# A change to a kernel

A Trainium2 kernel in raw Bass. Each change is traced through the code before it is run; then its result is given, and at the end why.

## The inputs

From the reference program:

~~~python
kernel_name = 'mk_prb_d2_jaxref_r8_95a273'
~~~

The reference program's inputs, by name, type and shape:

~~~text
L0_attn_x: float32 [2, 1024, 256]
L0_attn_W_rvk: float32 [768, 256]
L0_attn_W_out: float32 [256, 256]
L0_attn_time_decay: float32 [256]
L0_attn_time_first: float32 [256]
L0_ffn_Wr: float32 [256, 4]
L0_ffn_br: float32 [4]
L0_ffn_Wg: float32 [4, 256, 1024]
L0_ffn_Wu: float32 [4, 256, 1024]
L0_ffn_Wd: float32 [4, 1024, 256]
L1_attn_block_values: float32 [128, 64, 64, 16]
L1_attn_cols: int32 [128]
L1_attn_rows: int32 [128]
L1_ffn_weight: float32 [256, 256]
L1_ffn_rram_variation: float32 [256, 256]
~~~

## The kernel

This version passes the check below. Parts that the changes do not touch are left out, as marked.

~~~python
from contextlib import ExitStack
import numpy as np
import concourse.bass as bass
from concourse import mybir
F32 = mybir.dt.float32
I32 = mybir.dt.int32
F32R = mybir.dt.float32r
ALU = mybir.AluOpType
ACT = mybir.ActivationFunctionType
AX = mybir.AxisListType
ds = bass.ds
P = 128
BATCH, SEQ, C = 2, 1024, 256
NT = BATCH * SEQ // P
KC = C // P
NE, FF = 4, 1024
KF = FF // P
MT = NT + NE - 1
LOADS = MT + 2
QT = 512
ROUNDS = BATCH * SEQ // QT
NBLK, BS, KS = 128, 64, 16
NROW = SEQ // BS
TAPS = KS // 2
XW = C + KS
SUPERS = 4
MACROS = 2 * SUPERS
BW = KS * BS // 2
MW = 2 * BW
TRASH = MACROS * TAPS * 2
RING = 4
TH_X, TH_W, SC_W = 0.33, 0.2, 0.6
# ... lines 33 to 35 left out
STATE = 5
RP = 6
# ... lines 38 to 40 left out
def build(nc, x, w_rvk, w_out, decay, first, w_r, b_r, w_g, w_u, w_d, blocks, cols, rows, w_t, rram, out):
    x_v = x.rearrange("(i p) c -> p i c", p=P)
    out_v = out.rearrange("(i p) c -> p i c", p=P)
    slots_x = nc.dram_tensor("slots_x", (LOADS * P, C), F32).ap()
    slots_y = nc.dram_tensor("slots_y", (MT * P, C), F32).ap()
    with ExitStack() as ctx:
        place = {}
        def sb(name, shape, dt=F32):
            place[name] = -(-nc.sbuf_base // 32) * 32
            return ctx.enter_context(nc.sbuf_tensor(name, shape, dt))
        def over(name, base, first_col, cols_):
            return nc.alloc_sbuf_tensor_at(name, [P, cols_], F32R, offset=place[base] + 4 * first_col)[:, :]
# ... lines 53 to 58 left out
        assert 2 * per_r == per_e and ROUNDS == 4
        big = sb("big", [P, NE * per_e + per_r + STATE * (QT + 1) + 2 * QT])
        up_at, down_at = KC * FF, 2 * KC * FF
        kvr_loop = big[:, (NE - 1) * per_e:NE * per_e + per_r].rearrange("p (j c a t) -> p j c a t",
                                                                       j=ROUNDS - 1, c=KC, a=3)
        kvr0 = sb("kvr0", [P, 1, KC, 3, QT])
        at = 0
        def part(cols_):
# ... lines 67 to 69 left out
            return big[:, at - cols_:at]
        xc = part(NT * XW).rearrange("p (b i u) -> p b i u", b=BATCH, i=NROW // 2)
        yg_at = at
        yg = part(NT * C).rearrange("p (i c) -> p i c", i=NT)
        tr = sb("tr", [P, KC, NT * P])
        acc_cols = MACROS * MW
        acc = sb("acc", [P, acc_cols + MW])
        x_in = big[:, 0:NT * C].rearrange("p (i c) -> p i c", i=NT)
        xn = big[:, per_e:per_e + NT * C].rearrange("p (i c) -> p i c", i=NT)
        acc_runs = acc[:, :].rearrange("p (g o) -> p g o", o=BS)
        acc_slots = acc[:, 0:acc_cols].rearrange("p (g w) -> p g w", g=MACROS)
        ring = sb("ring", [P, RING, BW])
        w2 = [w.rearrange("p (h j m) -> p h j m", h=2, j=TAPS)
              for w in (kvr0[:, :, :, :, :].rearrange("p a c q t -> p (a c q t)")[:, 0:2 * MW],
                        ring[:, :, :].rearrange("p n w -> p (n w)"), acc[:, 0:2 * MW], acc[:, 2 * MW:4 * MW])]
        spare = part(MW).rearrange("p (h j o) -> p h j o", h=2, j=TAPS)
        halved = part(2 * MW).rearrange("p (h j q o) -> p h j q o", h=2, j=TAPS, q=2)
        wk = big[:, NE * per_e:]
        opq = wk[:, per_r:per_r + STATE * (QT + 1)].rearrange("p (a t) -> p a t", a=STATE)
        o0 = per_r + STATE * (QT + 1)
        b1, b2 = (wk[:, o0 + n * QT:o0 + (n + 1) * QT] for n in range(2))
# ... lines 91 to 98 left out
        th = sb("th", [P, 2, 512])
# ... lines 100 to 105 left out
        wrvk_sb = big[:, w_at:w_at + KC * 3 * C].rearrange("p (k c) -> p k c", k=KC)
        wr_sb = sb("wr_sb", [P, KC, NE])
        br_sb = sb("br_sb", [P, NE])
        dec = sb("dec", [P, KC])
        wv = sb("wv", [P, KC])
        uv = sb("uv", [P, KC])
        carry = sb("carry", [P, KC, ROUNDS + 2, STATE])
# ... lines 113 to 125 stand in the diff
        cols_i = sb("cols_i", [P, NBLK], I32)
        rc_i = sb("rc_i", [P, 2], I32)
        slot_i = sb("slot_i", [P, NBLK], I32)
        spill = sb("spill", [P, NBLK])
        lower = sb("lower", [P, 1])
        rp_i = sb("rp_i", [P, 2], I32)
        cp_i = sb("cp_i", [P, NBLK], I32)
        own_half = sb("own_half", [P, NBLK])
# ... lines 134 to 136 left out
        pos_i = sb("pos_i", [P, NT], I32)
        eid_i = sb("eid_i", [P, LOADS], I32)
        used_i = sb("used_i", [P, 1], I32)
        top_w = sb("top_w", [P, NT])
        stats = sb("stats", [P, NT, 6])
        mv = sb("mv", [P, NT, 2])
        ve = sb("ve", [P, NT])
        eps = sb("eps", [P, 1])
# ... lines 145 to 151 stand in the diff
        e2 = 2 * per_e
        x_hi = over("x_hi", "tr", 0, NT * P * KC).rearrange("p (k n) -> p k n", k=KC)
        x_lo = over("x_lo", "big", e2, NT * P * KC).rearrange("p (k n) -> p k n", k=KC)
        w_hi = over("w_hi", "big", e2 + NT * P * KC, KC * 3 * C).rearrange("p (k c) -> p k c", k=KC)
        w_lo = over("w_lo", "big", w_at, KC * 3 * C).rearrange("p (k c) -> p k c", k=KC)
        wr_2 = over("wr_2", "big", e2 + NT * P * KC + KC * 3 * C, KC * 2 * NE).rearrange("p (k e) -> p k e", k=KC)
        assert NT * P * KC + KC * 3 * C + KC * 2 * NE <= per_e
# ... lines 159 to 174 stand in the diff
        key = b2[:, 128:256]
        odd = key
        same = b2[:, 256:384]
        tmp = b2[:, 384:512]
# ... lines 179 to 184 left out
        keyc, seenc, firstc, fidx, gid, rowf, colf = (sm[:, n:n + 1] for n in range(7))
        pg = [bank("pg0"), bank("pg1")]
        pu = [bank("pu0"), bank("pu1")]
        pt = [bank("pt0"), bank("pt1")]
# ... lines 189 to 195 stand in the diff
        s_x = [sem(f"s_x{n}") for n in range(4)]
        s_c = sem("s_c")
        s_az = sem("s_az")
        s_wr = sem("s_wr")
# ... lines 200 to 203 left out
        s_k = sem("s_k")
# ... lines 205 to 208 left out
        s_w2 = sem("s_w2")
        s_xo = sem("s_xo")
        s_tp = sem("s_tp")
        s_ta = sem("s_ta")
        s_tv = sem("s_tv")
        s_wh = sem("s_wh")
        s_wl = sem("s_wl")
        s_lg = sem("s_lg")
        s_sub = sem("s_sub")
        s_el = sem("s_el")
        s_oh = sem("s_oh")
        s_cn = sem("s_cn")
        s_pi = sem("s_pi")
        s_pos = sem("s_pos")
# ... lines 223 to 270 left out
        s_sd2 = sem("s_sd2")
        s_sm = sem("s_sm")
        s_ws = [sem(f"s_ws{n}") for n in range(SUPERS)]
        s_sp = sem("s_sp")
# ... lines 275 to 287 stand in the diff
            def step(eng, ins):
                ins.then_inc(s, 1)
                count[0] += 1
                eng.wait_ge(s, count[0])
# ... lines 292 to 295 left out
        TAIL = LOOP + ROUND_TILES * (ROUNDS - 1)
        MAYBE = MT - 2
        LATE_LOADS = TAIL + 1
        def rest(eng, tile_, finish):
            used = eng.value_load(used_i[0:1, 0:1], min_val=NT, max_val=MT)
# ... lines 301 to 309 left out
        def skip_counts(eng, pairs_):
            for s_, now, _ in pairs_:
                eng.wait_ge(s_, now)
            for s_, _, more in pairs_:
                eng.sem_inc(s_, more)
        @block.sync
        def _(sp):
            def load_x(n):
# ... lines 318 to 326 stand in the diff
            sp.dma_start(rows_i[:, :], rows.partition_broadcast(P)).then_inc(s_c, 16)
            sp.dma_start(cols_i[:, :], cols.partition_broadcast(P)).then_inc(s_c, 16)
            sp.dma_start(rc_i[:, 0:1], rows.unsqueeze(1)).then_inc(s_c, 16)
            sp.dma_start(rc_i[:, 1:2], cols.unsqueeze(1)).then_inc(s_c, 16)
            sp.wait_ge(s_k, 1)
            sp.dma_start(slots_x.rearrange("(i p) c -> p i c", p=P),
                         zero.unsqueeze(1).to_broadcast([P, LOADS, C])).then_inc(s_zf, 16)
            sp.dma_start(slots_y[MAYBE * P:MT * P, :].rearrange("(i p) c -> p i c", p=P),
                         zero.unsqueeze(1).to_broadcast([P, MT - MAYBE, C])).then_inc(s_zf, 16)
            def load_part(e, part_):
                w = big[:, e * per_e:(e + 1) * per_e]
# ... lines 338 to 341 left out
            def load_chunk(e, part_, q):
                w = big[:, e * per_e:(e + 1) * per_e]
# ... lines 344 to 350 left out
                sp.dma_start(to, from_).then_inc(s_we[e], 16)
            def expert_here(e):
                sp.wait_ge(s_we[e], 16 * (CHUNKS if e else 3))
# ... lines 354 to 361 stand in the diff
            sp.wait_ge(s_sc, 16 * NT)
            sp.dma_start(xs[:, :], slots_x[0:P, :]).then_inc(s_xs, 16)
            full = NBLK // RING
# ... lines 365 to 378 left out
            sp.wait_ge(s_rv, RP * ROUNDS)
# ... lines 380 to 386 left out
            sp.wait_ge(s_wk, UNIT * KC * (ROUNDS - 1))
# ... lines 388 to 416 left out
        def _(g):
            step = stepper(s_k)
            step(g, g.memset(zero, 0.0))
            step(g, g.memset(eps[:, :], EPS))
            step(g, g.memset(ones[:, :], 1.0))
            step(g, g.memset(ident[:, :], 0.0))
            step(g, g.memset(lower[0:64, :], 0.0))
            step(g, g.memset(lower[64:128, :], 1.0))
            step(g, g.affine_select(out=ident[:, :], in_=ident[:, :], compare_op=ALU.not_equal, fill=1.0,
                                    base=0, pattern=[[-1, P]], channel_multiplier=1))
            step(g, g.affine_select(out=before[:, :], in_=ones[:, :], compare_op=ALU.is_gt, fill=0.0,
                                    base=0, pattern=[[1, P]], channel_multiplier=-1))
            step(g, g.affine_select(out=after, in_=ones[:, :], compare_op=ALU.is_gt, fill=0.0,
                                    base=0, pattern=[[-1, P]], channel_multiplier=1))
            step(g, g.iota(iota, pattern=[[1, P]], base=0, channel_multiplier=0,
                           allow_small_or_imprecise_dtypes=True))
            step(g, g.iota(iota_r, pattern=[[-1, P]], base=P, channel_multiplier=0,
                           allow_small_or_imprecise_dtypes=True))
            step(g, g.iota(starts[:, :], pattern=[[P, NT]], base=0, channel_multiplier=0,
# ... lines 436 to 448 stand in the diff
            for i in range(NT):
# ... lines 450 to 456 stand in the diff
                if not first_add:
                    g.wait_ge(s_ba, n)
                a = acc_runs[:, ds(slot, TAPS, 2), :]
                g.tensor_tensor(a, a, ring[:, place, :].rearrange("p (j o) -> p j o", j=TAPS), ALU.add)\
# ... lines 461 to 471 left out
            for i in range(NT):
                if i == 4:
                    g.memset(xc[:, :, :, 0:KS - 1], 0.0).then_inc(s_zz, 1)
                g.indirect_dma_start(out=yg[:, i, :], out_offset=None, in_=slots_y,
                                     in_offset=bass.IndirectOffsetOnAxis(ap=pos_i[:, i:i + 1], axis=0))\
                    .then_inc(s_gy[i // 4], 16)
        @block.scalar
        def _(a):
# ... lines 480 to 486 stand in the diff
                a.activation(ve[:, 4 * m:4 * m + 4], mv[:, 4 * m:4 * m + 4, 1], ACT.Sqrt, bias=eps[:, 0:1])\
                    .then_inc(s_sd, 1)
            def normal(m):
                a.wait_ge(s_rs, m + 1)
                for i in range(4 * m, 4 * m + 4):
                    a.activation(xn[:, i, :], x_in[:, i, :], ACT.Identity, bias=nmr[:, i:i + 1],
# ... lines 493 to 515 stand in the diff
            a.activation(wv[:, :], dec[:, :], ACT.Exp).then_inc(s_cu, 1)
            def piece(j, p, src):
                c, kind = p // 3, p % 3
                a.wait_ge(s_rv, RP * j + p + 1)
                dst = (kvr_loop[:, j - 1] if j else kvr0[:, 0])[:, c, kind, :]
                if kind == 2:
                    a.activation(dst, src[:, :], ACT.Tanh, scale=0.5).then_inc(s_re, 1)
                else:
                    a.activation(dst, src[:, :], ACT.Copy).then_inc(s_re, 1)
            def exps(n, c):
                a.wait_ge(s_wk, UNIT * n + 3)
                a.activation(b2, b1, ACT.Relu).then_inc(s_ex, 1)
                a.activation(b3, b1, ACT.Relu, scale=-1.0).then_inc(s_ex, 1)
# ... lines 529 to 533 left out
            def scaled(n, c):
                a.wait_ge(s_wk, UNIT * n + 6)
                a.activation(fade, opq[:, 3, 1:QT + 1], ACT.Copy, scale=cab[:, 1, c:c + 1]).then_inc(s_ex, 1)
            def load_slot_tile(s):
                a.dma_start(xs[:, :], slots_x[ds(s * P, P), :]).then_inc(s_xs, 16)
            def slot_tile_out(s, par):
                a.wait_ge(s_xt, s + 1)
                a.activation(xs_t[:, par, :, :], py[:, C:C + KC * P].rearrange("p (k n) -> p k n", k=KC), ACT.Copy)\
                    .then_inc(s_xe, 1)
                load_slot_tile(s + 1)
            def half_t(s, f):
                a.wait_ge(s_tr, 2 * s + f + 1)
                a.activation(h_t[:, 4 * f:4 * f + 4, :], pt[0][:, :].rearrange("p (k n) -> p k n", k=4), ACT.Copy)\
                    .then_inc(s_ht, 1)
            def tanh(s, f):
                a.wait_ge(s_gu, 2 * s + f + 1)
                a.activation(th[:, f, :], pg[f][:, :], ACT.Tanh, scale=0.5).then_inc(s_th, 1)
            def y_out(s, par, reuse):
                a.wait_ge(s_y, s + 1)
                a.wait_ge(s_ys[par], reuse + 16)
                a.activation(y_sb[:, par, :], py[:, 0:C], ACT.Copy).then_inc(s_ye, 1)
# ... lines 555 to 571 left out
            for q in range(RP * ROUNDS):
                if q == SOFTMAX_AT:
                    a.wait_ge(s_sub, 1)
                    a.activation(ex, lg, ACT.Exp).then_inc(s_el, 1)
                if q == EXPS_AT:
# ... lines 577 to 582 left out
                piece(q // RP, q % RP, ring_banks[q % 5])
            slot_tile_out(0, 0)
            def all_tiles(unit):
                tile(0, 0, unit((1, 1)), first_tile=True)
                tile(1, 1, late=unit((1, 1)), stored=0)
                with a.Fori(0, ROUNDS - 1) as it:
# ... lines 589 to 593 left out
                for s in range(TAIL, MAYBE):
                    if s == LATE_LOADS:
                        a.wait_ge(s_wk, UNIT * 2 * ROUNDS)
# ... lines 597 to 602 left out
            a.wait_ge(s_pos, 1)
            e9 = a.value_load(eid_i[0:1, E3_TILE:E3_TILE + 1], min_val=0, max_val=NE - 1)
            with a.If(e9 > NE - 2):
                exps(1, 1)
                scaled(1, 1)
                with a.Fori(1, ROUNDS) as j:
# ... lines 609 to 634 left out
            for i in range(NT):
                a.wait_ge(s_qt, i + 1)
                a.activation(xqt_r[:, :, col_of(i):col_of(i) + P],
                             four[i % 2][:, 0:KC * P].rearrange("p (k n) -> p k n", k=KC), ACT.Copy).then_inc(s_qe, 1)
# ... lines 639 to 656 stand in the diff
                w0 = (2 - kind) * C + c * P
                parts = [(w, src, k) for k in range(KC) for w, src in ((w_hi, x_hi), (w_lo, x_hi), (w_hi, x_lo))]
                for n, (w, src, k) in enumerate(parts):
                    mm = t.matmul(dst[:, :], w[:, k, w0:w0 + P], src[:, k, j * QT:(j + 1) * QT],
                                  start=(n == 0), stop=(n == len(parts) - 1))
                mm.then_inc(s_rv, 1)
            def logits(m):
                t.wait_ge(s_ta, 2 * m + 2)
                t.wait_ge(s_tv, 2 * m + 2)
                for i in range(4 * m, 4 * m + 4):
                    for q, (src, k) in enumerate((src, k) for src in (x_hi, x_lo) for k in range(KC)):
                        mm = t.matmul(py[:, 2 * NE * i:2 * NE * i + 2 * NE], src[:, k, col_of(i):col_of(i) + P],
                                      wr_2[:, k, :], start=(q == 0), stop=(q == 2 * KC - 1))
                mm.then_inc(s_lg, 1)
            def pieces(q0, q1):
# ... lines 672 to 708 stand in the diff
                        mm = t.matmul(dst[:, :], xs_t[:, par, k, :],
                                      big[:, ds(e * per_e + (w_at + k * FF + 512 * f), 512)],
                                      start=(k == 0), stop=(k == KC - 1))
                mm.then_inc(s_gu, 1)
            def turn_h(s, f, first_half=False):
# ... lines 714 to 716 left out
                for k in range(4):
                    q = 4 * f + k
                    mm = t.transpose(pt[0][:, k * P:(k + 1) * P], h[:, q * P:(q + 1) * P], ident[:, :])
                mm.then_inc(s_tr, 1)
            def turn_slots(s, py_free=None):
# ... lines 722 to 724 left out
                for k in range(KC):
                    mm = t.transpose(py[:, C + k * P:C + (k + 1) * P], xs[:, k * P:(k + 1) * P], ident[:, :])
                mm.then_inc(s_xt, 1)
            def down(s, after_turn=0):
                e = t.value_load(eid_i[0:1, ds(s, 1)], min_val=0, max_val=NE - 1)
# ... lines 730 to 732 left out
                for k in range(KF):
                    mm = t.matmul(py[:, 0:C], h_t[:, k, :], big[:, ds(e * per_e + (down_at + k * C), C)],
                                  start=(k == 0), stop=(k == KF - 1))
                mm.then_inc(s_y, 1)
            def tile(s, par, first_tile=False, py_free=None):
                e = t.value_load(eid_i[0:1, ds(s, 1)], min_val=0, max_val=NE - 1)
# ... lines 739 to 749 left out
                if first_tile:
                    t.wait_ge(s_re, RP * ROUNDS)
# ... lines 752 to 754 left out
            t.wait_ge(s_pos, 1)
            t.wait_ge(s_cv, 1)
            t.wait_ge(s_re, RP * ROUNDS)
# ... lines 758 to 760 left out
            with t.Fori(0, ROUNDS - 1) as it:
# ... lines 762 to 773 left out
            t.wait_ge(s_wk, UNIT * 2 * ROUNDS)
            def attend(i):
                t.matmul(eight[i // 2][:, C * (i % 2):C * (i % 2) + C], ident[:, :], x1[:, i, :],
                         start=True, stop=False)
                for k in range(KC):
                    mm = t.matmul(eight[i // 2][:, C * (i % 2):C * (i % 2) + C], tr[:, k, col_of(i):col_of(i) + P], wout_sb[:, k, :],
                                  start=False, stop=(k == KC - 1))
                mm.then_inc(s_at, 1)
# ... lines 782 to 787 left out
            def dense(i):
# ... lines 789 to 791 left out
                dst = four[2 + i % 2][:, 0:C]
                parts = [(k, w) for k in range(KC) for w in (wt_hi, wt_lo)]
                for n, (k, w) in enumerate(parts):
                    mm = t.matmul(dst, xqt_r[:, k, col_of(i):col_of(i) + P],
                                  w[:, k, :], start=(n == 0), stop=(n == 2 * KC - 1))
                mm.then_inc(s_f, 1)
            t.wait_ge(s_zz, 1)
            t.wait_ge(s_ba, NBLK)
            for b in range(BATCH):
# ... lines 801 to 803 left out
                for s in range(SUPERS):
                    t.wait_ge(s_ws[s], 64)
                    c = t.value_load(scol_i[0:1, s:s + 1], min_val=0, max_val=NROW // 2 - 1)
                    for tap in range(KS):
                        mm = t.matmul(eight[SUPERS * b + s][:, 0:C], w2[s][:, tap % 2, tap // 2, :],
                                      xc[:, b, ds(c, 1), tap:tap + C].rearrange("p a u -> p (a u)"),
                                      start=(tap == 0), stop=(tap == KS - 1))
                    mm.then_inc(s_z1, 1)
            many = t.value_load(pairs_i[0:1, 0:1], min_val=0, max_val=NBLK)
            with t.If(many > SUPERS):
                t.wait_ge(s_za, 2 * SUPERS)
                t.sem_inc(s_sp, 1)
                with t.Fori(0, NBLK) as n:
                    c = t.value_load(cp_i[0:1, ds(n, 1)], min_val=0, max_val=NROW // 2 - 1)
                    t.wait_ge(s_sm, n * 2 + 2)
                    t.wait_ge(s_sv, n + 1)
                    for tap in range(KS):
                        mm = t.matmul(pt[0][:, :].rearrange("p (b u) -> p b u", b=BATCH),
# ... lines 822 to 824 left out
                    mm.then_inc(s_sp, 1)
            t.wait_ge(s_w1, 1)
            t.wait_ge(s_za, SUPERS)
            for i in range(NT):
                t.wait_ge(s_xq, i // 8 + 1)
# ... lines 830 to 837 stand in the diff
            dense(NT - 1)
        @block.vector
        def _(v):
            step = stepper(s_p)
            def moments(m):
                own = range(4 * m, 4 * m + 4)
                v.wait_ge(s_x[m], 16)
                for i in own:
                    ins = v.bn_stats(stats[:, i, :], x_in[:, i, :])
                step(v, ins)
                for i in own:
                    ins = v.bn_aggr(mv[:, i, :], stats[:, i, :])
                ins.then_inc(s_ve, 1)
            def scales(m):
                own = slice(4 * m, 4 * m + 4)
                v.wait_ge(s_sd, m + 1)
                step(v, v.reciprocal(rstd[:, own], ve[:, own]))
                v.scalar_tensor_tensor(out=nmr[:, own], in0=mv[:, own, 0], scalar=-1.0, in1=rstd[:, own],
                                       op0=ALU.mult, op1=ALU.mult).then_inc(s_rs, 1)
            def low(n):
# ... lines 858 to 893 stand in the diff
            step(v, v.scalar_tensor_tensor(out=key, in0=slot_i[:, :], scalar=float(NROW), in1=cp_i[:, :],
                                           op0=ALU.mult, op1=ALU.add))
            step(v, v.scalar_tensor_tensor(out=keyc, in0=rp_i[:, 0:1], scalar=float(NROW), in1=rp_i[:, 1:2],
                                           op0=ALU.mult, op1=ALU.add))
            step(v, v.tensor_copy(sm[:, 5:7], rp_i[:, :]))
# ... lines 899 to 927 stand in the diff
            step(v, v.scalar_tensor_tensor(out=spill[:, :], in0=tmp, scalar=float(2 * TAPS), in1=odd,
                                           op0=ALU.mult, op1=ALU.add))
            step(v, v.tensor_copy(rows_i[:, :], slot_i[:, :]))
            step(v, v.tensor_tensor(tmp, same, after, ALU.mult))
            step(v, v.tensor_reduce(seenc, tmp, AX.X, ALU.add))
            step(v, v.tensor_scalar(firstc, seenc, 0.0, None, ALU.is_equal))
            v.tensor_scalar(first_b, ones[:, :], firstc, None, ALU.mult).then_inc(s_fb, 1)
            step(v, v.tensor_tensor(tmp, same, iota_r, ALU.mult))
            step(v, v.tensor_reduce(fidx, tmp, AX.X, ALU.max))
            step(v, v.tensor_scalar(fidx, fidx, -1.0, float(P), ALU.mult, ALU.add))
            step(v, v.tensor_scalar(same, iota, fidx, None, ALU.is_equal))
            v.wait_ge(s_gp, 1)
            step(v, v.tensor_tensor(tmp, same, py[:, 256:384], ALU.mult))
            step(v, v.tensor_reduce(gid, tmp, AX.X, ALU.add))
            step(v, v.tensor_scalar(gid_d, ident[:, :], gid, None, ALU.mult))
            step(v, v.tensor_scalar(row_b, ones[:, :], rowf, None, ALU.mult))
            step(v, v.tensor_scalar(col_b, ones[:, :], colf, None, ALU.mult))
            v.tensor_scalar(sel, iota[:, 0:MACROS], gid, firstc, ALU.is_equal, ALU.mult).then_inc(s_gd, 1)
            v.wait_ge(s_gt, 1)
            step(v, v.scalar_tensor_tensor(out=tmp, in0=py[:, 256:384], scalar=float(4 * TAPS), in1=spill[:, :],
                                           op0=ALU.mult, op1=ALU.add))
            step(v, v.tensor_scalar(slot_i[:, :], tmp, float(TRASH), None, ALU.min))
            step(v, v.tensor_scalar(tmp, odd, lower[:, 0:1], None, ALU.is_equal))
            step(v, v.scalar_tensor_tensor(out=spill[:, :], in0=py[:, 256:384], scalar=float(SUPERS), in1=tmp,
                                           op0=ALU.is_ge, op1=ALU.mult))
            step(v, v.tensor_copy(srow_i[:, :], py[:, 384:384 + MACROS]))
            step(v, v.tensor_copy(scol_i[:, :], py[:, 400:400 + MACROS]))
            v.tensor_copy(pairs_i[:, :], py[:, 416:417]).then_inc(s_cv, 1)
# ... lines 956 to 962 stand in the diff
            step(v, v.tensor_scalar(wv[:, :], wv[:, :], -1.0, None, ALU.mult))
            step(v, v.tensor_tensor(hs[:, 0, :], wv[:, :], uv[:, :], ALU.add))
            v.tensor_scalar(hs[:, 1, :], hs[:, 0, :], 0.0, None, ALU.min).then_inc(s_hs, 1)
            v.wait_ge(s_hs, 1)
            v.tensor_scalar(hs[:, 0, :], hs[:, 0, :], -1.0, 0.0, ALU.mult, ALU.min).then_inc(s_hs, 1)
            def wkv(n, j, c, part_, j_static=False):
                kvr = kvr0 if j_static else kvr_loop
                jr = 0 if j_static else j - 1
                kk, vv, tt = (kvr[:, ds(jr, 1), c, q, :].rearrange("p a t -> p (a t)") for q in range(3))
# ... lines 972 to 975 left out
                w_b = wv[:, c:c + 1].to_broadcast([P, QT])
# ... lines 977 to 980 left out
                pieces = RP * j + 3 * c
                steps = [
                    lambda: v.tensor_copy(opq[:, :, 0:1], carry[:, c, ds(j, 1), :].rearrange("p a q -> p q a")),
                    lambda: scan(o_new, w_b, kk, opq[:, 0, 0:1], ALU.add, ALU.max),
                    lambda: stt(out=b1, in0=o_old, scalar=wv[:, c:c + 1], in1=kk, op0=ALU.add, op1=ALU.subtract),
                    lambda: tt_(add_new, up_new, vv, ALU.mult),
                    lambda: scan(qs_new, up_old, fade, opq[:, 2, 0:1], ALU.add, ALU.mult),
                    lambda: scan(ps_new, add_old, fade, opq[:, 1, 0:1], ALU.add, ALU.mult),
                    lambda: stt(out=b1, in0=qs_new, scalar=ca, in1=gain, op0=ALU.mult, op1=ALU.add),
                    lambda: v.reciprocal(b1, b1),
                    lambda: v.tensor_copy(carry[:, c, ds(j + 2, 1), :].rearrange("p a q -> p q a"),
                                          opq[:, :, QT:QT + 1]),
                    lambda: stt(out=fade, in0=ps_new, scalar=ca, in1=fade, op0=ALU.mult, op1=ALU.add),
                    lambda: stt(out=fade, in0=tt, scalar=1.0, in1=fade, op0=ALU.add, op1=ALU.mult),
                    lambda: stt(out=tr[:, c, ds(j * QT, QT)], in0=fade, scalar=0.5, in1=b1, op0=ALU.mult, op1=ALU.mult),
                ]
                assert len(steps) == UNIT
                waits = {1: [(s_re, pieces + 1)],
                         3: [(s_re, pieces + 2), (s_ex, EXPS * n + 3)],
# ... lines 1000 to 1002 left out
                         10: [(s_re, pieces + 3)],
                         11: [(s_rv, RP * j + RP)]}
# ... lines 1005 to 1009 left out
            def act_half(s, f):
                v.wait_ge(s_th, 2 * s + f + 1)
                v.scalar_tensor_tensor(out=th[:, f, :], in0=th[:, f, :], scalar=1.0, in1=pu[f][:, :],
                                       op0=ALU.add, op1=ALU.mult).then_inc(s_ha, 1)
                v.wait_ge(s_ha, 2 * s + f + 1)
                v.scalar_tensor_tensor(out=h[:, 512 * f:512 * f + 512], in0=pg[f][:, :], scalar=0.5,
                                       in1=th[:, f, :], op0=ALU.mult, op1=ALU.mult).then_inc(s_h, 1)
# ... lines 1017 to 1025 left out
            def all_tiles(unit):
                for s in range(LOOP):
                    tile(s, unit((1, 0, 1)), *PARTS[s], j_static=True)
                with v.Fori(0, ROUNDS - 1) as it:
# ... lines 1030 to 1033 left out
            e9 = v.value_load(eid_i[0:1, E3_TILE:E3_TILE + 1], min_val=0, max_val=NE - 1)
            with v.If(e9 > NE - 2):
                wkv(1, 0, 1, (0, UNIT), j_static=True)
                with v.Fori(1, ROUNDS) as j:
# ... lines 1038 to 1049 left out
            pos_w, neg_w = th[:, 0, :].rearrange("p (k c) -> p k c", k=KC), th[:, 1, :].rearrange("p (k c) -> p k c", k=KC)
            step(v, v.tensor_scalar(pos_w, wt_sb, TH_W, SC_W, ALU.is_gt, ALU.mult))
            step(v, v.tensor_scalar(neg_w, wt_sb, -TH_W, -SC_W, ALU.is_lt, ALU.mult))
            step(v, v.tensor_tensor(pos_w, pos_w, neg_w, ALU.add))
            step(v, v.tensor_tensor(pos_w, pos_w, rr_sb, ALU.add))
            step(v, v.tensor_scalar(wt_hi, pos_w, -0.5, None, ALU.mult))
            v.scalar_tensor_tensor(out=wt_lo, in0=pos_w, scalar=-0.5, in1=wt_hi.bitcast(F32), op0=ALU.mult,
                                   op1=ALU.subtract).then_inc(s_w1, 1)
            v.wait_ge(s_q0, 1)
            def sums_of(m):
# ... lines 1060 to 1062 left out
                for i in own:
                    v.scalar_tensor_tensor(out=x1[:, i, :], in0=yg[:, i, :], scalar=top_w[:, i:i + 1],
                                           in1=eight[i // 2][:, C * (i % 2):C * (i % 2) + C],
                                           op0=ALU.mult, op1=ALU.add).then_inc(s_a1, 1)
                v.wait_ge(s_a1, 4 * m + 4)
                for i in own:
                    ins = v.bn_stats(stats[:, i, :], x1[:, i, :])
                step(v, ins)
                for i in own:
                    ins = v.bn_aggr(mv[:, i, :], stats[:, i, :])
                step(v, ins)
                v.tensor_scalar(ve[:, 4 * m:4 * m + 4], mv[:, 4 * m:4 * m + 4, 1], EPS, None, ALU.add).then_inc(s_v1, 1)
            def normalise(m):
# ... lines 1076 to 1080 left out
                for i in (4 * m, 4 * m + 1):
                    v.tensor_scalar(xc[:, i // 8, i % 8, KS - 1:KS - 1 + C], x1[:, i, :], mv[:, i, 0:1],
                                    rstd[:, i:i + 1], ALU.subtract, ALU.mult).then_inc(s_ln, 1)
            for m in range(4):
                sums_of(m)
                normalise(m)
            v.wait_ge(s_ln, NT // 2)
# ... lines 1088 to 1096 stand in the diff
                for s in range(SUPERS):
                    r = v.value_load(srow_i[0:1, s:s + 1], min_val=0, max_val=NROW // 2 - 1)
                    v.wait_ge(s_z1, b * SUPERS + s + 1)
                    if b or s:
                        v.wait_ge(s_za, b * SUPERS + s)
                    rows_ = x1_rows[:, b, ds(r, 1), :].rearrange("p a c -> p (a c)")
                    v.tensor_tensor(rows_, rows_, eight[SUPERS * b + s][:, 0:C], ALU.add).then_inc(s_za, 1)
# ... lines 1104 to 1108 left out
            with v.If(many > SUPERS):
                v.sem_inc(s_sv, 1)
                with v.Fori(0, NBLK) as n:
                    v.wait_ge(s_sd2, n * 32 + 32)
                    for q in range(2):
                        v.tensor_scalar(halved[:, :, :, q, :], spare[:, :, :, :], own_half[:, ds(n, 1)], None, ALU.mult)\
# ... lines 1115 to 1119 left out
                    v.scalar_tensor_tensor(out=rows_, in0=pt[0][:, :].rearrange("p (b u) -> p b u", b=BATCH),
                                           scalar=spill[:, ds(n, 1)], in1=rows_, op0=ALU.mult, op1=ALU.add)\
                        .then_inc(s_sv, 1)
                v.wait_ge(s_sv, NBLK + 1)
            for i in range(NT):
                v.wait_ge(s_f, i + 1)
                v.tensor_tensor(x1[:, i, :], x1[:, i, :], four[2 + i % 2][:, 0:C], ALU.add).then_inc(s_fa, 1)
def kernel(**inputs):
# ... lines 1128 to 1132 left out
    blk = a["L1_attn_block_values"].reshape(NBLK, BS, BS, TAPS, 2)
# ... lines 1134 to 1158 left out
~~~

## The check

Each version is built for the chip and then run in the instruction-level simulator with its race detector on. The run must end, and the outputs must be finite and agree with the reference within bounds. A version can fail by a data race, a semaphore race, a deadlock, NaN or inf, wrong values, a read of memory that it has not written, or a refusal by the build. The simulator fills memory that was never written with NaN and refuses most reads of bytes that still belong to an earlier tile.

## Change 1, to the kernel above

~~~diff
--- before.py
+++ after.py
@@ -113,13 +113,15 @@
         hs = sb("hs", [P, 2, KC])
         cab = sb("cab", [P, 2, KC])
         ident = sb("ident", [P, P])
-        ident_r = sb("ident_r", [P, P], F32R)
         before = th[:, 0, 0:P]
         after = h[:, 0:P]
         zero = h[:, P:P + C]
         iota = h_t[:, 0, :]
         iota_r = h_t[:, 1, :]
         ones = th[:, 0, P:2 * P]
+        not_before = th[:, 0, 2 * P:3 * P]
+        new_token = th[:, 0, 384:448]
+        new_expert = th[:, 0, 448:512]
         starts = sb("starts", [P, NT])
         tiles = sb("tiles", [P, LOADS])
         rows_i = sb("rows_i", [P, NBLK], I32)
@@ -145,7 +147,7 @@
         root0 = sb("root0", [P, 1])
         rstd = sb("rstd", [P, NT])
         nmr = sb("nmr", [P, NT])
-        xq_r = over("xq_r", "big", yg_at, NT * C).rearrange("p (i c) -> p i c", i=NT)
+        xq = yg
         xqt_r = over("xqt_r", "tr", 0, NT * C).rearrange("p (k n) -> p k n", k=KC)
         wt_hi = over("wt_hi", "big", NE * per_e + o1 + 512, KC * C).rearrange("p (k c) -> p k c", k=KC)
         wt_lo = over("wt_lo", "th", 512, KC * C).rearrange("p (k c) -> p k c", k=KC)
@@ -159,16 +161,15 @@
         lg = b1[:, 0:64].rearrange("p (i e) -> p i e", e=NE)
         mx = b1[:, 64:80]
         oh = b1[:, 80:144].rearrange("p (i e) -> p i e", e=NE)
-        seen = b1[:, 208:224]
-        seen_2 = b1[:, 144:160]
+        hits = b1[:, 144:208]
         ex = b1[:, 224:288].rearrange("p (i e) -> p i e", e=NE)
         sums = b1[:, 288:304]
         incl = b1[:, 304:368].rearrange("p (e i) -> p e i", e=NE)
         cmp = b1[:, 368:432].rearrange("p (e i) -> p e i", e=NE)
-        t_e = b1[:, 432:436]
-        t_end = b1[:, 436:440]
-        t_beg = b1[:, 440:444]
-        ps = b1[:, 444:508].rearrange("p (i e) -> p i e", e=NE)
+        t_e = b1[:, 432:437]
+        t_at = b1[:, 437:442]
+        t_beg, t_end = t_at[:, 0:NE], t_at[:, 1:1 + NE]
+        ps = b1[:, 444:508].rearrange("p (e i) -> p e i", e=NE)
         pos = b2[:, 0:16]
         ecmp = b2[:, 16:16 + 3 * LOADS].rearrange("p (s e) -> p s e", e=3)
         eid = b2[:, 80:80 + LOADS]
@@ -189,7 +190,7 @@
         py = bank("py")
         pr = bank("pr")
         four = [pg[0], pu[0], pg[1], pu[1]]
-        turned = four + [pt[1], pt[0], pr]
+        turned = [pg[0], pt[1], pr]
         ring_banks = [pu[0], pg[1], pu[1], pt[0], pg[0]]
         eight = four + pt + [py, pr]
         fade, gain = pt[1][:, :], pr[:, :]
@@ -275,13 +276,13 @@
         s_sv = sem("s_sv")
         s_o = sem("s_o")
         block = ctx.enter_context(nc.Block())
-        N_CONST = 13
+        N_CONST = 19
         WARM_UP = 12
         E3_TURN = 22
         CHUNKS = 12
-        EXPS_AT = 13
+        EXPS_AT = 19
         SCALED_AT = EXPS_AT + 3
-        SOFTMAX_AT = 3
+        SOFTMAX_AT = 6
         N_SMALL = 7
         def stepper(s):
             count = [0]
@@ -318,9 +319,10 @@
                 sp.dma_start(x_in[:, 4 * n:4 * n + 4, :], x_v[:, 4 * n:4 * n + 4, :]).then_inc(s_x[n], 16)
             load_x(0)
             sp.dma_start(wr_sb[:, :, :], w_r.rearrange("(k p) e -> p k e", p=P)).then_inc(s_rw, 16)
-            for n in range(1, 4):
-                load_x(n)
+            load_x(1)
             sp.dma_start(wrvk_sb[:, :, :], w_rvk.rearrange("(k p) c -> p k c", p=P)).then_inc(s_wr, 16)
+            load_x(2)
+            load_x(3)
             sp.dma_start(br_sb[:, :], b_r.partition_broadcast(P)).then_inc(s_c, 16)
             sp.dma_start(dec[:, :], decay).then_inc(s_c, 16)
             sp.dma_start(uv[:, :], first).then_inc(s_c, 16)
@@ -354,8 +356,6 @@
                 sp.sem_inc(s_wt, 1)
             for n in range(RING):
                 sp.dma_start(ring[:, n, :], blocks[n]).then_inc(s_bk[n], 16)
-            sp.dma_start(acc[:, :].rearrange("p (g c) -> p g c", c=C),
-                         zero.unsqueeze(1).to_broadcast([P, (acc_cols + MW) // C, C])).then_inc(s_az, 16)
             sp.wait_ge(s_xo, NT)
             for q in range(3):
                 load_part(0, q)
@@ -436,13 +436,24 @@
                            allow_small_or_imprecise_dtypes=True))
             step(g, g.iota(tiles[:, :], pattern=[[1, LOADS]], base=0, channel_multiplier=0,
                            allow_small_or_imprecise_dtypes=True))
+            step(g, g.memset(not_before, -1.0))
+            step(g, g.affine_select(out=not_before, in_=not_before, compare_op=ALU.is_ge, fill=0.0,
+                                    base=0, pattern=[[-1, P]], channel_multiplier=1))
+            step(g, g.memset(th[:, 0, 384:512], 1.0))
+            step(g, g.memset(new_token.rearrange("p (i e) -> p i e", e=NE)[:, :, 0:1], 0.0))
+            step(g, g.memset(new_expert.rearrange("p (e i) -> p e i", e=NE)[:, :, 0:1], 0.0))
+            step(g, g.memset(t_e[:, 0:1], 0.0))
             g.wait_ge(s_wh, 1)
             g.tensor_tensor(wr_2[:, :, NE:], wr_sb[:, :, :], wr_2[:, :, 0:NE].bitcast(F32), ALU.subtract)\
                 .then_inc(s_wl, 1)
             g.wait_ge(s_wr, 16)
-            g.tensor_copy(w_hi, wrvk_sb[:, :, :]).then_inc(s_wh, 1)
-            g.wait_ge(s_wh, 2)
-            g.tensor_tensor(w_lo, wrvk_sb[:, :, :], w_hi.bitcast(F32), ALU.subtract).then_inc(s_w2, 1)
+            for c in range(KC):
+                whole, hi, lo = (w.rearrange("p k (d c n) -> p k d c n", d=3, c=KC)[:, :, :, c, :]
+                                 for w in (wrvk_sb, w_hi, w_lo))
+                g.tensor_copy(hi, whole).then_inc(s_wh, 1)
+                g.wait_ge(s_wh, 2 + c)
+                g.tensor_tensor(lo, whole, hi.bitcast(F32), ALU.subtract).then_inc(s_w2, 1)
+            g.memset(acc[:, :], 0.0).then_inc(s_az, 1)
             g.wait_ge(s_pi, 1)
             g.wait_ge(s_xo, NT)
             g.wait_ge(s_zf, 32)
@@ -450,7 +461,7 @@
                 g.indirect_dma_start(out=slots_x, out_offset=bass.IndirectOffsetOnAxis(ap=pos_i[:, i:i + 1], axis=0),
                                      in_=xn[:, i, :], in_offset=None).then_inc(s_sc, 16)
             g.wait_ge(s_cv, 1)
-            g.wait_ge(s_az, 16)
+            g.wait_ge(s_az, 1)
             def add_block(n, place, turn, first_add=False):
                 slot = g.value_load(slot_i[0:1, ds(n, 1)], min_val=0, max_val=TRASH)
                 g.wait_ge(s_bk[place], 16 * turn)
@@ -480,7 +491,7 @@
             def high(n):
                 a.wait_ge(s_tp, n + 1)
                 a.activation(x_hi[:, :, col_of(2 * n):col_of(2 * n) + 2 * P].rearrange("p k (t n) -> p k t n", t=2),
-                             turned[n % 7][:, :].rearrange("p (t k n) -> p k t n", t=2, k=KC), ACT.Copy)\
+                             turned[n % 3][:, :].rearrange("p (t k n) -> p k t n", t=2, k=KC), ACT.Copy)\
                     .then_inc(s_ta, 1)
             def deviation(m):
                 a.wait_ge(s_ve, m + 1)
@@ -493,23 +504,22 @@
                                  scale=rstd[:, i:i + 1]).then_inc(s_xo, 1)
             a.wait_ge(s_k, 2)
             a.activation(root0[:, :], eps[:, :], ACT.Sqrt).then_inc(s_q2, 1)
-            a.wait_ge(s_k, N_CONST)
             deviation(0)
             normal(0)
             a.wait_ge(s_rw, 16)
             a.activation(wr_2[:, :, 0:NE], wr_sb[:, :, :], ACT.Copy).then_inc(s_wh, 1)
+            high(0)
             deviation(1)
-            high(0)
             high(1)
-            deviation(2)
             normal(1)
-            deviation(3)
-            normal(2)
             high(2)
             high(3)
+            deviation(2)
+            normal(2)
+            high(4)
+            deviation(3)
+            high(5)
             normal(3)
-            high(4)
-            high(5)
             high(6)
             high(7)
             a.wait_ge(s_c, 16 * N_SMALL)
@@ -639,18 +649,19 @@
         @block.tensor
         def _(t):
             t.wait_ge(s_k, 7)
-            for n in range(WARM_UP):
-                t.matmul(pr[:, 0:P], ident[:, :], ident[:, :], start=True, stop=True)
-            t.wait_ge(s_k, N_CONST)
+            def stay_warm(n):
+                for _ in range(n):
+                    t.matmul(pr[:, 0:P], ident[:, :], ident[:, :], start=True, stop=True)
+            stay_warm(WARM_UP)
             def turn_pair(n):
                 t.wait_ge(s_xo, 2 * n + 2)
-                if n >= 7:
-                    t.wait_ge(s_ta, n - 6)
-                    t.wait_ge(s_tv, n - 6)
+                if n >= 3:
+                    t.wait_ge(s_ta, n - 2)
+                    t.wait_ge(s_tv, n - 2)
                 for tt in range(2):
                     for k in range(KC):
                         q = (tt * KC + k) * P
-                        mm = t.transpose(turned[n % 7][:, q:q + P], xn[:, 2 * n + tt, k * P:(k + 1) * P], ident[:, :])
+                        mm = t.transpose(turned[n % 3][:, q:q + P], xn[:, 2 * n + tt, k * P:(k + 1) * P], ident[:, :])
                 mm.then_inc(s_tp, 1)
             def piece(j, p, dst):
                 c, kind = p // 3, p % 3
@@ -672,37 +683,45 @@
                 for q in range(q0, q1):
                     if q >= 5:
                         t.wait_ge(s_re, q - 4)
+                    else:
+                        t.wait_ge(s_w2, 1 + q // 3)
+                        t.wait_ge(s_ta, 7 if q == 4 else 2)
+                        t.wait_ge(s_tv, 7 if q == 4 else 2)
                     piece(q // RP, q % RP, ring_banks[q % 5])
-            for n in range(4):
-                turn_pair(n)
+            turn_pair(0)
+            turn_pair(1)
+            stay_warm(8)
+            turn_pair(2)
+            turn_pair(3)
+            pieces(0, 1)
             t.wait_ge(s_wh, 1)
             t.wait_ge(s_wl, 1)
             logits(0)
             turn_pair(4)
             turn_pair(5)
+            pieces(1, 2)
             logits(1)
             turn_pair(6)
             turn_pair(7)
-            t.wait_ge(s_w2, 1)
-            pieces(0, 1)
             logits(2)
-            pieces(1, 2)
+            pieces(2, 3)
             logits(3)
-            pieces(2, 4)
+            pieces(3, 6)
+            t.wait_ge(s_k, N_CONST)
             t.wait_ge(s_oh, 1)
-            t.matmul(py[:, 128:192], before[:, :], oh.rearrange("p i e -> p (i e)"), start=True, stop=True)
-            t.matmul(py[:, 192:256], ones[:, :], oh.rearrange("p i e -> p (i e)"), start=True, stop=True)\
+            t.matmul(py[:, 128:192], not_before, oh.rearrange("p i e -> p e i"), start=True, stop=True)
+            t.matmul(py[:, 192:256], ones[:, :], oh.rearrange("p i e -> p e i"), start=True, stop=True)\
                 .then_inc(s_cn, 1)
-            pieces(4, 8)
+            pieces(6, 11)
             t.wait_ge(s_fb, 1)
             t.matmul(py[:, 256:384], first_b, before[:, :], start=True, stop=True).then_inc(s_gp, 1)
-            pieces(8, 10)
+            pieces(11, 14)
             t.wait_ge(s_gd, 1)
             t.matmul(py[:, 256:384], ones[:, :], gid_d, start=True, stop=True)
             t.matmul(py[:, 384:384 + MACROS], row_b, sel, start=True, stop=True)
             t.matmul(py[:, 400:400 + MACROS], col_b, sel, start=True, stop=True)
             t.matmul(py[:, 416:417], first_b, ones[:, 0:1], start=True, stop=True).then_inc(s_gt, 1)
-            pieces(10, RP * ROUNDS)
+            pieces(14, RP * ROUNDS)
             def gate_up(s, par, f, e):
                 for dst, w_at in ((pg[f], 0), (pu[f], up_at)):
                     for k in range(KC):
@@ -830,8 +849,7 @@
                 if i >= 2:
                     t.wait_ge(s_qe, i - 1)
                 for k in range(KC):
-                    mm = t.matmul(four[i % 2][:, k * P:(k + 1) * P], xq_r[:, i, k * P:(k + 1) * P],
-                                  ident_r[:, :], start=True, stop=True)
+                    mm = t.transpose(four[i % 2][:, k * P:(k + 1) * P], xq[:, i, k * P:(k + 1) * P], ident[:, :])
                 mm.then_inc(s_qt, 1)
                 if i:
                     dense(i - 1)
@@ -858,36 +876,54 @@
                 v.wait_ge(s_ta, n + 1)
                 own = slice(col_of(2 * n), col_of(2 * n) + 2 * P)
                 v.tensor_tensor(x_lo[:, :, own].rearrange("p k (t n) -> p k t n", t=2),
-                                turned[n % 7][:, :].rearrange("p (t k n) -> p k t n", t=2, k=KC),
+                                turned[n % 3][:, :].rearrange("p (t k n) -> p k t n", t=2, k=KC),
                                 x_hi[:, :, own].bitcast(F32).rearrange("p k (t n) -> p k t n", t=2),
                                 ALU.subtract).then_inc(s_tv, 1)
-            v.wait_ge(s_k, N_CONST)
             moments(0)
             scales(0)
             moments(1)
-            moments(2)
             scales(1)
-            moments(3)
-            scales(2)
             low(0)
             low(1)
+            moments(2)
+            low(2)
+            scales(2)
+            low(3)
+            moments(3)
             scales(3)
-            for n in range(2, NT // 2):
+            for n in range(4, NT // 2):
                 low(n)
+            v.wait_ge(s_k, N_CONST)
             v.wait_ge(s_c, 16 * N_SMALL)
             v.wait_ge(s_lg, ROUNDS)
             halves = py[:, 0:128].rearrange("p (i h e) -> p h i e", h=2, e=NE)
+            flat = "p i e -> p (i e)"
             step(v, v.tensor_tensor(lg, halves[:, 0], br_sb[:, :].unsqueeze(1).to_broadcast([P, NT, NE]), ALU.add))
             step(v, v.tensor_tensor(lg, lg, halves[:, 1], ALU.add))
             step(v, v.tensor_reduce(mx, lg, AX.X, ALU.max))
+            step(v, v.tensor_tensor(oh, lg, mx.unsqueeze(2).to_broadcast([P, NT, NE]), ALU.is_ge))
+            step(v, v.tensor_tensor_scan(hits, new_token, oh.rearrange(flat), 0.0, ALU.mult, ALU.add))
+            v.scalar_tensor_tensor(out=oh.rearrange(flat), in0=hits, scalar=1.0, in1=oh.rearrange(flat),
+                                   op0=ALU.is_equal, op1=ALU.mult).then_inc(s_oh, 1)
             v.tensor_tensor(lg, lg, mx.unsqueeze(2).to_broadcast([P, NT, NE]), ALU.subtract).then_inc(s_sub, 1)
-            v.wait_ge(s_sub, 1)
-            step(v, v.tensor_scalar(oh, lg, 0.0, None, ALU.is_ge))
-            step(v, v.tensor_tensor(seen, oh[:, :, 0], oh[:, :, 1], ALU.max))
-            step(v, v.tensor_tensor(seen_2, seen, oh[:, :, 2], ALU.max))
-            step(v, v.tensor_tensor(oh[:, :, 1], oh[:, :, 1], oh[:, :, 0], ALU.is_gt))
-            step(v, v.tensor_tensor(oh[:, :, 2], oh[:, :, 2], seen, ALU.is_gt))
-            v.tensor_tensor(oh[:, :, 3], oh[:, :, 3], seen_2, ALU.is_gt).then_inc(s_oh, 1)
+            v.wait_ge(s_cn, 1)
+            step(v, v.tensor_tensor_scan(incl.rearrange("p e i -> p (e i)"), new_expert, py[:, 192:256], 0.0,
+                                         ALU.mult, ALU.add))
+            v.tensor_tensor(ps.rearrange("p e i -> p (e i)"), incl.rearrange("p e i -> p (e i)"), py[:, 128:192], ALU.add)
+            step(v, v.tensor_tensor(cmp, incl[:, :, NT - 1:NT].to_broadcast([P, NE, NT]),
+                                    starts[:, :].unsqueeze(1).to_broadcast([P, NE, NT]), ALU.is_gt))
+            step(v, v.tensor_reduce(t_e[:, 1:1 + NE], cmp, AX.X, ALU.add))
+            step(v, v.tensor_tensor_scan(t_at, ones[:, 0:1 + NE], t_e, 0.0, ALU.mult, ALU.add))
+            step(v, v.scalar_tensor_tensor(out=ps, in0=t_beg.unsqueeze(2).to_broadcast([P, NE, NT]), scalar=float(P),
+                                           in1=ps, op0=ALU.mult, op1=ALU.add))
+            step(v, v.tensor_tensor(ps, ps, oh.rearrange("p i e -> p e i"), ALU.mult))
+            step(v, v.tensor_reduce(pos, ps.rearrange("p e i -> p i e"), AX.X, ALU.add))
+            v.tensor_copy(pos_i[:, :], pos).then_inc(s_pi, 1)
+            step(v, v.tensor_copy(used_i[:, :], t_end[:, NE - 1:NE]))
+            step(v, v.tensor_tensor(ecmp, tiles[:, :].unsqueeze(2).to_broadcast([P, LOADS, 3]),
+                                    t_end[:, 0:3].unsqueeze(1).to_broadcast([P, LOADS, 3]), ALU.is_ge))
+            step(v, v.tensor_reduce(eid, ecmp, AX.X, ALU.add))
+            v.tensor_copy(eid_i[:, :], eid).then_inc(s_pos, 1)
             step(v, v.tensor_scalar(slot_i[:, :], rows_i[:, :], 1, None, ALU.arith_shift_right))
             step(v, v.tensor_scalar(cp_i[:, :], cols_i[:, :], 1, None, ALU.arith_shift_right))
             step(v, v.tensor_scalar(rp_i[:, :], rc_i[:, :], 1, None, ALU.arith_shift_right))
@@ -899,29 +935,6 @@
             step(v, v.tensor_scalar(same, key, keyc, None, ALU.is_equal))
             step(v, v.scalar_tensor_tensor(out=odd, in0=slot_i[:, :], scalar=-2.0, in1=rows_i[:, :],
                                            op0=ALU.mult, op1=ALU.add))
-            v.wait_ge(s_cn, 1)
-            total = py[:, 192:256].rearrange("p (i e) -> p e i", e=NE)
-            for e in range(NE):
-                ins = v.tensor_tensor_scan(incl[:, e, :], ones[:, 0:NT], total[:, e, :], 0.0, ALU.mult, ALU.add)
-            step(v, ins)
-            step(v, v.tensor_tensor(cmp, incl[:, :, NT - 1:NT].to_broadcast([P, NE, NT]),
-                                    starts[:, :].unsqueeze(1).to_broadcast([P, NE, NT]), ALU.is_gt))
-            step(v, v.tensor_reduce(t_e, cmp, AX.X, ALU.add))
-            step(v, v.tensor_tensor_scan(t_end, ones[:, 0:NE], t_e, 0.0, ALU.mult, ALU.add))
-            step(v, v.tensor_tensor(t_beg, t_end, t_e, ALU.subtract))
-            step(v, v.tensor_tensor(ps, incl.rearrange("p e i -> p i e"), py[:, 128:192].rearrange(
-                "p (i e) -> p i e", e=NE), ALU.add))
-            step(v, v.tensor_tensor(ps, ps, py[:, 192:256].rearrange("p (i e) -> p i e", e=NE), ALU.subtract))
-            step(v, v.tensor_scalar(t_beg, t_beg, float(P), None, ALU.mult))
-            step(v, v.tensor_tensor(ps, ps, t_beg.unsqueeze(1).to_broadcast([P, NT, NE]), ALU.add))
-            step(v, v.tensor_tensor(ps, ps, oh, ALU.mult))
-            step(v, v.tensor_reduce(pos, ps, AX.X, ALU.add))
-            v.tensor_copy(pos_i[:, :], pos).then_inc(s_pi, 1)
-            step(v, v.tensor_copy(used_i[:, :], t_end[:, NE - 1:NE]))
-            step(v, v.tensor_tensor(ecmp, tiles[:, :].unsqueeze(2).to_broadcast([P, LOADS, 3]),
-                                    t_end[:, 0:3].unsqueeze(1).to_broadcast([P, LOADS, 3]), ALU.is_ge))
-            step(v, v.tensor_reduce(eid, ecmp, AX.X, ALU.add))
-            v.tensor_copy(eid_i[:, :], eid).then_inc(s_pos, 1)
             step(v, v.scalar_tensor_tensor(out=tmp, in0=cp_i[:, :], scalar=-2.0, in1=cols_i[:, :],
                                            op0=ALU.mult, op1=ALU.add))
             step(v, v.tensor_scalar(own_half[:, :], tmp, lower[:, 0:1], None, ALU.is_equal))
@@ -956,7 +969,6 @@
             v.wait_ge(s_el, 1)
             step(v, v.tensor_reduce(sums, ex, AX.X, ALU.add))
             step(v, v.reciprocal(top_w[:, :], sums))
-            step(v, v.tensor_copy(ident_r[:, :], ident[:, :]))
             step(v, v.memset(carry[:, :, :, 0:1], -1e38))
             step(v, v.memset(carry[:, :, :, 1:STATE], 0.0))
             v.wait_ge(s_cu, 1)
@@ -1088,9 +1100,9 @@
             def quantise(b):
                 v.wait_ge(s_lo, 4 * b + 4)
                 src = xc[:, b, :, KS - 1:KS - 1 + C]
-                dst = xq_r[:, 8 * b:8 * b + 8, :]
+                dst = xq[:, 8 * b:8 * b + 8, :]
                 step(v, v.tensor_scalar(dst, src, TH_X, None, ALU.is_gt))
-                v.scalar_tensor_tensor(out=dst, in0=src, scalar=-TH_X, in1=dst.bitcast(F32), op0=ALU.is_lt,
+                v.scalar_tensor_tensor(out=dst, in0=src, scalar=-TH_X, in1=dst, op0=ALU.is_lt,
                                        op1=ALU.subtract).then_inc(s_xq, 1)
             quantise(0)
             def conv_sums(b):
~~~

### Trace

1. The hunks, in order.
   - Constants: `ident_r` goes. `not_before`, `new_token` and `new_expert` take `th[:, 0, 256:512]`.
   - `xq_r` becomes `xq = yg`.
   - `b1` scratch: `hits` is 144:208, `t_e` 432:437, `t_at` 437:442; `ps` is now expert-major.
   - `turned` shrinks from seven banks to `pg[0], pt[1], pr`.
   - `N_CONST` 19, `EXPS_AT` 19, `SOFTMAX_AT` 6.
   - Sync queue: loads reordered, the DMA that zeroed `acc` removed.
   - Pool: six new constants, `w_hi`/`w_lo` in two column halves, `acc` memset, `s_az` waited at 1.
   - Scalar: `high`, `deviation` and `normal` reordered, the `s_k` wait removed.
   - Tensor: pairs, logits and pieces interleaved, new waits for q<5, `not_before` matmul, later `t.transpose` on `xq`.
   - Vector: `low`/`moments` order, first-maximum by scan, positions computed earlier, `ident_r` copy removed, `quantise` in F32.

2. Is 19 the right count? Through `tiles` there are 13 `step` calls. The new ones are memset `not_before` 14, select 15, memset of 384:512 16, `new_token` 17, `new_expert` 18 and `t_e[:, 0:1]` 19. The count agrees.

3. Which readers lost the early `s_k` wait? Scalar reads `eps` after `a.wait_ge(s_k, 2)`. Tensor needs `ident`, finished by `t.wait_ge(s_k, 7)`. The vector moments read no constant; `ones`, `starts`, `new_token` and `t_e` are read after its moved `v.wait_ge(s_k, N_CONST)`. Tensor takes the same wait before `not_before`. All are written before being read.

4. Three transpose banks: can a pair overwrite one still being read? Pairs 0..7 use pg0, pt1, pr, pg0, pt1, pr, pg0, pt1. Pair 3 waits for `s_ta`, `s_tv` >= 1, pair 5 for 3, pair 7 for 5; in each case the previous user has been read by both engines. `stay_warm(8)` writes `pr` before pair 2, with no reader outstanding and both writers on the tensor queue. The bank reuse is covered.

5. Pieces against these banks. q=0..3 use pu0, pg1, pu1 and pt0, none of them in `turned`. q=4 uses pg0, last held by pair 6, and waits for `s_ta`, `s_tv` >= 7. q=5 returns to pu0 with `s_re` >= 1. The fade and gain banks, pt1 and pr, are written at `exps` after `s_wk` >= 3, and vector reaches that only after all `low` calls. No bank conflict follows.

6. Is x ready for each piece? `col_of` is left out. The `carry` index j to j+2 suggests that rounds alternate batches; round 0 then needs tiles 0..3, which is pairs 0 and 1, and the wait is 2. For later rounds, `logits(3)` waits for both counters at 8 and stands before `pieces(3, 6)`. Every column is therefore ready from q=3 under any mapping.

7. Weight halves. `w0 = (2 - kind) * C + c * P` selects block d=2-kind, half c, which matches `(d c n)` with n=128. q=0..2 need half 0 (`s_w2` >= 1), and q=3,4 wait for 2; q=5 follows in queue order. On Pool, `s_wh` is 1 from scalar, then 2 and 3, and each `lo` waits for its own `hi`. Half 1's copy reads columns that half 0's subtraction does not write. Closed.

8. Early deadlock? Pair 4 needs `s_xo` >= 10, from `normal(2)`, which needs `scales(2)`, which needs `deviation(2)` after `high(3)`. Pair 3 needs only counts of 1. `scales(3)` needs `deviation(3)` after `high(4)`; pair 4 follows piece 0 and `logits(0)`, which need `s_tv` >= 2, Pool's `s_wl` and first `s_w2`. `high(5)` needs pair 5, hence `s_tv` >= 3, and `low(2)` stands before `scales(3)`. `logits(1)` needs 4, and `low(3)` also stands before it. Pair 6 needs `normal(3)`, after `high(5)`. Pair 7 needs `low(4)`, after `scales(3)`. The order drains.

9. Later deadlock? Scalar at q=6 waits for `s_sub`, which needs `logits(3)` only. Tensor's q=10 needs `s_re` >= 6, the pieces before that stop; `s_cn` is issued before q=6. q=13 needs `s_re` >= 9. At q=19 scalar waits for `s_wk` >= 3; vector passes `s_gt` (issued after q=13), `s_el` and `s_cu`, and its first unit needs early pieces only. At q=22 `s_wk` >= 6 needs four `s_ex` increments, already issued. No cycle.

10. First maximum. `hits` runs `state = new_token * state + oh`, resetting at e=0. With maxima at e=1 and e=3, hits are 0,1,1,2, so `is_equal 1` times `oh` leaves e=1. The missing `step` after the last `oh` write closes through `s_oh`, the tensor matmul and `v.wait_ge(s_cn, 1)`. The subtraction into `lg` comes after the comparison's step, and `ex` at 224:288 touches none of `incl`, `cmp` or `ps`.

11. Positions. `not_before[q, p]` is -1 for q - p >= 0, so the matmul gives minus the count at or after p. Adding the inclusive tile sum leaves earlier tiles plus earlier partitions, equal to the old `incl + before - total`. For p=127 with its own hit, incl 5 gives 4; correct. `new_expert` resets each group of 16. The scan over `t_e` = 0,n0..n3 gives `t_at` = 0,n0,n0+n1 and so on, so `t_beg` and `t_end` are exclusive and inclusive. `ps` is written unstepped, but the stepped `cmp` behind it on the in-order vector queue precedes its reader.

12. Is the permuted moving operand legal? `oh.rearrange("p i e -> p e i")` is [128,4,16] with steps 4-element and 1-token group swapped, 64 columns, into `py[:, 128:192]`, 64 contiguous. The partition remains dim 0. Element counts agree although the ranks differ; this is the least certain builder point.

13. Scratch overlap: `th` columns 256:512 may share bytes with helpers in the left-out lines, `first_b` for instance. Vector's last reads of `new_token` and `new_expert`, and tensor's read of `not_before` (by `s_cn`), precede vector's helper writes. `py` reads at 128:256 finish before `s_fb` allows tensor's next write there.

14. `acc`: the memset covers all 9216 columns before the adds on the same queue, with `s_az` waited at 1. No printed wait still expects 16.

15. Quantised path: `xq` keeps the bytes of `yg`; values -1, 0, 1 pass an F32 transpose with F32 `ident` into an F32 bank exactly, and scalar's Copy writes `xqt_r` as before. No printed line still reads `ident_r` or `xq_r`.

16. Weighing: no fault was found. The riskiest new access is piece q=4 writing pg0 after pair 6, closed by `t.wait_ge(s_ta, 7 if q == 4 else 2)` and its `s_tv` twin. The residual doubt is the rank of the matmul operand and waits in left-out lines. The forecast is a pass.

Verdict before the run: it passes the check (chance of passing: 83 in 100).

### Result

The version passed the check.

## Why change 1 passed

A near version read memory that it had not written, or went out of bounds:

~~~text
RuntimeError: Attempt to read data for sbuf tensor cp_i (id: 35) accessed memory that's uninitialized
~~~

From that version to this one:

~~~diff
--- before.py
+++ after.py
@@ -925,9 +925,4 @@
             step(v, v.tensor_reduce(eid, ecmp, AX.X, ALU.add))
             v.tensor_copy(eid_i[:, :], eid).then_inc(s_pos, 1)
-            step(v, v.scalar_tensor_tensor(out=tmp, in0=cp_i[:, :], scalar=-2.0, in1=cols_i[:, :],
-                                           op0=ALU.mult, op1=ALU.add))
-            step(v, v.tensor_scalar(own_half[:, :], tmp, lower[:, 0:1], None, ALU.is_equal))
-            step(v, v.scalar_tensor_tensor(out=spill[:, :], in0=tmp, scalar=float(2 * TAPS), in1=odd,
-                                           op0=ALU.mult, op1=ALU.add))
             step(v, v.tensor_scalar(slot_i[:, :], rows_i[:, :], 1, None, ALU.arith_shift_right))
             step(v, v.tensor_scalar(cp_i[:, :], cols_i[:, :], 1, None, ALU.arith_shift_right))
@@ -940,4 +935,9 @@
             step(v, v.tensor_scalar(same, key, keyc, None, ALU.is_equal))
             step(v, v.scalar_tensor_tensor(out=odd, in0=slot_i[:, :], scalar=-2.0, in1=rows_i[:, :],
+                                           op0=ALU.mult, op1=ALU.add))
+            step(v, v.scalar_tensor_tensor(out=tmp, in0=cp_i[:, :], scalar=-2.0, in1=cols_i[:, :],
+                                           op0=ALU.mult, op1=ALU.add))
+            step(v, v.tensor_scalar(own_half[:, :], tmp, lower[:, 0:1], None, ALU.is_equal))
+            step(v, v.scalar_tensor_tensor(out=spill[:, :], in0=tmp, scalar=float(2 * TAPS), in1=odd,
                                            op0=ALU.mult, op1=ALU.add))
             step(v, v.tensor_copy(rows_i[:, :], slot_i[:, :]))
~~~

The change moves the token-position block, which ends with `v.tensor_copy(eid_i[:, :], eid).then_inc(s_pos, 1)`, ahead of the block-index arithmetic. The risky point is where the moved block is cut. The three statements that stood directly behind it compute `tmp`, `own_half` and `spill` from `cp_i`, `cols_i`, `lower` and `odd`. They must stay below `step(v, v.tensor_scalar(cp_i[:, :], cols_i[:, :], 1, None, ALU.arith_shift_right))`, the first printed write of `cp_i`, and below the write of `odd`.

In this version they follow both, and each `step` waits for the write to complete. The near version carried the three statements up with the block. The first of them, with `in0=cp_i[:, :]`, then ran before `cp_i` had been written, and the simulator stopped with "Attempt to read data for sbuf tensor cp_i (id: 35) accessed memory that's uninitialized". Restoring their place is the only difference. The deciding rule, that a buffer is written before it is read, comes from the code's order and the message.

From outside itself the moved block needs `ones`, `new_expert`, `starts`, `tiles`, the first column of `t_e`, `oh` and the counts in `py`. `v.wait_ge(s_k, N_CONST)`, with 19 Pool steps, and `v.wait_ge(s_cn, 1)` cover them. What the near order would compute on a chip was not run.

The trace in hindsight. The forecast was right. Steps 3 and 11 carried most of the vector reordering: constants behind the 19 count, and the new position arithmetic. No step followed `cp_i`, `own_half` or `spill` across the moved block, which is where the near version broke. Step 9 is false where it says `s_sub` "needs `logits(3)` only": vector also passes `v.wait_ge(s_k, N_CONST)`, 19, and `v.wait_ge(s_c, 16 * N_SMALL)`, 112, first; neither closes a cycle. Step 8 is false where it says pair 3 "needs only counts of 1": it also waits for `s_xo` >= 8, from `normal(1)`, which stands before `high(2)` and closes no cycle. Step 9's `s_ex` count and the calls at q=19 and q=22 rest partly on left-out lines, as do `col_of` in step 6 and the helper aliases in step 13. The result settles step 12's doubt: the builder accepts the permuted `oh` operand.

To carry over. When a block of statements is moved up within one engine's queue, check the statements at its cut end too: each that moves must still follow the first write of every buffer it reads, here `cp_i` and `odd`.
